# A change to a kernel

A Trainium2 kernel in Tile for eight cores. Each change is traced through the code before it is run; then its result is given, and at the end why.

## The reference

~~~python
import numpy as np
import jax
import jax.numpy as jnp
def _softmax(x, axis=-1):
    return jax.nn.softmax(x, axis=axis)
def _gelu(x):
    return jax.nn.gelu(x, approximate=True)
def _silu(x):
    return jax.nn.silu(x)
def _sigmoid(x):
    return jax.nn.sigmoid(x)
def _layernorm(x, axis=-1, eps=1e-5):
    m = jnp.mean(x, axis=axis, keepdims=True)
    v = jnp.var(x, axis=axis, keepdims=True)
    return (x - m) / jnp.sqrt(v + eps)
def _scatter_add(tgt, idx, src, axis=0):
    return tgt.at[idx].add(src)
def _segment_sum(src, seg, n):
    return jax.ops.segment_sum(src, seg, n)
kernel_name = 'mk_adj_preln_d1_adj_128_a03a24'
def setup_float32(seed: int = 0):
    np.random.seed(seed)
    _w = jnp.asarray
    def _rec_inputs():
        import jax
        import jax.numpy as jnp
        _gk = jax.random.key(0)
        x = -0.000929 + 1 * jax.random.normal(jax.random.fold_in(_gk, 1), (8192, 128), jnp.float32)
        _a = jax.random.bernoulli(jax.random.fold_in(_gk, 2), 0.000976562, (8192, 8192))
        _a = jnp.logical_or(_a, jnp.eye(8192, dtype=bool))
        _af = _a.astype(jnp.float32)
        _af = _af * jax.random.uniform(jax.random.fold_in(_gk, 3), (8192, 8192), jnp.float32, 0.05, 1e+09)
        adj = _af
        return x, adj
    x, adj = _rec_inputs()
    def _L0_gnn_setup():
        import jax, jax.numpy as jnp
        import numpy as np
        N, F_IN, F_OUT, H = (8192, 128, 128, 4)
        NEG = -1000000000.0
        key = jax.random.key(0)
        k1, k2, k3, k4, k5 = jax.random.split(key, 5)
        x = jax.random.normal(k1, (N, F_IN), dtype=jnp.float32)
        edge = jax.random.uniform(k2, (N, N)) < 0.05
        mask = jnp.where(edge, 0.0, NEG).astype(jnp.float32)
        def xavier(k, shape, fan_in, fan_out):
            lim = float(np.sqrt(6.0 / (fan_in + fan_out)))
            return jax.random.uniform(k, shape, minval=-lim, maxval=lim, dtype=jnp.float32)
        W = xavier(k3, (H, F_IN, F_OUT), F_IN, F_OUT)
        a_src = xavier(k4, (H, F_OUT), F_OUT, 1)
        a_tgt = xavier(k5, (H, F_OUT), F_OUT, 1)
        return {'x': x, 'mask': mask, 'W': W, 'a_src': a_src, 'a_tgt': a_tgt}
    _L0_gnn_all = _L0_gnn_setup()
    _L0_gnn_in = {k: v for k, v in _L0_gnn_all.items() if k in ('W', 'a_src', 'a_tgt', )}
    del _L0_gnn_all
    return {
        "x": x,
        "adj": adj,
        "L0_gnn_W": _L0_gnn_in["W"],
        "L0_gnn_a_src": _L0_gnn_in["a_src"],
        "L0_gnn_a_tgt": _L0_gnn_in["a_tgt"],
    }
def reference_float32(x, adj, L0_gnn_W, L0_gnn_a_src, L0_gnn_a_tgt):
    import jax
    import jax.numpy as jnp
    def _L0_gnn_ref(x, mask, W, a_src, a_tgt):
        import jax, jax.numpy as jnp
        import numpy as np
        N, F_IN, F_OUT, H = (8192, 128, 128, 4)
        NEG = -1000000000.0
        proj = jnp.einsum('nf,hfo->hno', x, W)
        s_src = jnp.einsum('hno,ho->hn', proj, a_src)
        s_tgt = jnp.einsum('hno,ho->hn', proj, a_tgt)
        scores = jax.nn.leaky_relu(s_src[:, :, None] + s_tgt[:, None, :], negative_slope=0.2)
        attn = jax.nn.softmax(mask[None, :, :] + scores, axis=1)
        vals = jnp.einsum('hij,hjo->hio', attn, proj)
        vals = vals + x[None, :, :]
        vals = jax.nn.elu(vals)
        return vals.mean(axis=0)
    h = jnp.maximum(_layernorm(x, axis=-1), 0.0)
    x = x + _L0_gnn_ref(h, adj, L0_gnn_W, L0_gnn_a_src, L0_gnn_a_tgt)
    return x
_drawn_inputs = setup_float32
def setup_float32(seed=0):
    import zlib
    import numpy as np
    out = dict(_drawn_inputs(seed))
    spreads = {}
    factors = {}
    for name, (base, spread) in spreads.items():
        noise = np.random.default_rng([zlib.crc32(name.encode()), seed]).standard_normal(out[name].shape)
        drawn = base * np.exp(spread * noise) if base else spread * noise
        out[name] = jnp.asarray(drawn.astype(out[name].dtype))
    for name, factor in factors.items():
        out[name] = (out[name] * factor).astype(out[name].dtype)
    return out
def setup_inputs():
    return {k: jnp.asarray(v).astype(jnp.bfloat16) for k, v in setup_float32(0).items()}
def reference(**inputs):
    out = reference_float32(**{k: v.astype(jnp.float32) for k, v in inputs.items()})
    return jax.tree.map(lambda v: v.astype(jnp.bfloat16), out)
~~~

## The kernel

This version passes the check below.

~~~python
from contextlib import ExitStack
from concourse import mybir, masks
import concourse.bass as bass
from concourse.kernels.custom_comms.mesh import tile_mesh_allgather_device
dt = mybir.dt
AF = mybir.ActivationFunctionType
ALU = mybir.AluOpType
AX = mybir.AxisListType
GROUPS = [list(range(8))]
NC = 8
RT = 8
H = 4
BW = 112
SW = 64
def input_shard_spec():
    rows = ("core_a", "core_b", "hbm")
    return {"x": (rows, None), "adj": (rows, None)}
SIZES = ((8,) * 8, (16,) * 4, (16,) * 4, (16, 16, 16, 8, 4, 4))
SEND = 3
RECV = 8
NMAX = 16
BIG = 6.0e4
KINDS = ("PQVQPQVQVQPQVQQV", "VPVVVQVPVVVVVPVV")
def kind(h, j):
    return KINDS[min(h, 1)][j % 16]
def kernel(tc, ins, outs):
    nc = tc.nc
    f32, bf, f16 = dt.float32, dt.bfloat16, dt.float16
    x, adj = ins["x"], ins["adj"]
    Wd, asd, atd = ins["L0_gnn_W"], ins["L0_gnn_a_src"], ins["L0_gnn_a_tgt"]
    out = outs[0]
    with (
        tc.sbuf_pool(name="const", bufs=1) as cp,
        tc.sbuf_pool(name="work", bufs=2) as wp,
        tc.psum_pool(name="xps", bufs=3) as xp,
        tc.psum_pool(name="accps", bufs=1) as accp,
        ExitStack() as stack,
    ):
        prostack = ExitStack()
        pr = prostack.enter_context(tc.sbuf_pool(name="pro", bufs=1))
        xj = pr.tile([128, RT, 128], bf, name="xj")
        xo = cp.tile([128, RT, 128], bf, name="xo")
        wsb = cp.tile([128, H, 128], bf, name="wsb")
        abc = pr.tile([128, 2 * H, 128], bf, name="abc")
        nc.sync.dma_start(out=xj[:], in_=x[:, :].rearrange("(b p) f -> p b f", p=128))
        nc.scalar.dma_start(out=wsb[:], in_=Wd[:, :, :].rearrange("h f o -> f h o"))
        nc.scalar.dma_start(out=abc[:, 0:H, :], in_=asd[:, :].unsqueeze(0).to_broadcast([128, H, 128]))
        nc.scalar.dma_start(out=abc[:, H:2 * H, :], in_=atd[:, :].unsqueeze(0).to_broadcast([128, H, 128]))
        nc.sync.dma_start(out=xo[:], in_=x[:, :].rearrange("(p b) f -> p b f", p=128))
        adjt = [cp.tile([128, 10, 1024], bf, name=f"adj{k}") for k in range(2)]
        def load_adj(g):
            t = adjt[g % 2]
            c = g % NC
            cols = slice(c * 1024, c * 1024 + 1024)
            for hf in range(2):
                r0 = hf * 512
                nc.sync.dma_start(
                    out=t[0:BW, hf * 5:hf * 5 + 4, :],
                    in_=adj[r0:r0 + 448, cols].rearrange("(b p) j -> p b j", p=BW),
                )
                nc.sync.dma_start(out=t[0:SW, hf * 5 + 4, :], in_=adj[r0 + 448:r0 + 512, cols])
            return t
        idf = pr.tile([128, 128], f32, name="idf")
        idb = cp.tile([128, 128], bf, name="idb")
        idh = cp.tile([128, 128], f16, name="idh")
        ones = pr.tile([128, 128], f32, name="ones")
        masks.make_identity(nc, idf[:])
        nc.vector.tensor_copy(out=idb[:], in_=idf[:])
        nc.vector.tensor_copy(out=idh[:], in_=idf[:])
        nc.vector.memset(ones[:], 1.0)
        onesb = pr.tile([1, 1024], bf, name="onesb")
        nc.vector.memset(onesb[:], 1.0)
        for k in range(2):
            nc.scalar.dma_start(out=adjt[k][BW:BW + 1, :, :], in_=onesb[:].unsqueeze(1).to_broadcast([1, 10, 1024]))
            for q in (4, 9):
                nc.scalar.dma_start(out=adjt[k][SW:SW + 1, q, :], in_=onesb[:])
        aug = cp.tile([128, H, 2, 512], bf, name="aug")
        nc.gpsimd.memset(aug[:], 0.0)
        nc.gpsimd.tensor_copy(
            out=aug[0:BW, :, :, 0:448].rearrange("p h s (b k) -> p (h s) b k", b=4),
            in_=idb[0:BW, 0:BW].unsqueeze(1).unsqueeze(1).to_broadcast([BW, 2 * H, 4, BW]),
        )
        nc.gpsimd.tensor_copy(
            out=aug[0:SW, :, :, 448:512].rearrange("p h s k -> p (h s) k"),
            in_=idb[0:SW, 0:SW].unsqueeze(1).to_broadcast([SW, 2 * H, SW]),
        )
        hpay = cp.tile([128, 1024], bf, name="hpay")
        stpay = cp.tile([128, 64], f32, name="stpay")
        pay0 = hpay[:]
        bst = pr.tile([128, RT, 6], f32, name="bst")
        mv = pr.tile([128, RT, 2], f32, name="mv")
        rstd = pr.tile([128, RT], f32, name="rstd")
        hn = pr.tile([128, RT, 128], bf, name="hn")
        for b in range(RT):
            nc.vector.bn_stats(out=bst[:, b, :], in_=xj[:, b, :])
        for b in range(RT):
            nc.vector.bn_aggr(out=mv[:, b, :], in_=bst[:, b, :])
        nc.vector.tensor_scalar(out=rstd[:], in0=mv[:, :, 1], scalar1=1e-5, scalar2=None, op0=ALU.add)
        nc.scalar.activation(rstd[:], rstd[:], AF.Sqrt)
        nc.vector.reciprocal(out=rstd[:], in_=rstd[:])
        warm = pr.tile([128, 1], f32, name="warm")
        nc.scalar.activation(warm[:], rstd[:, 0:1], AF.Exp, scale=0.0)
        for b in range(RT):
            nc.vector.tensor_scalar(out=hn[:, b, :], in0=xj[:, b, :], scalar1=mv[:, b, 0:1], scalar2=rstd[:, b:b + 1], op0=ALU.subtract, op1=ALU.mult)
        nc.vector.tensor_scalar(out=pay0, in0=hn[:].rearrange("p b f -> p (b f)"), scalar1=0.0, scalar2=None, op0=ALU.max)
        prod = pr.tile([128, H, 128], f32, name="prod")
        wst = pr.tile([128, 2 * H], f32, name="wst")
        wstb = pr.tile([128, 2 * H], bf, name="wstb")
        for k in range(2):
            nc.vector.tensor_tensor(out=prod[:], in0=wsb[:], in1=abc[:, k * H:(k + 1) * H, :], op=ALU.mult)
            nc.vector.tensor_reduce(out=wst[:, k * H:(k + 1) * H], in_=prod[:], op=ALU.add, axis=AX.X)
        nc.vector.tensor_copy(out=wstb[:], in_=wst[:])
        wrep = cp.tile([128, H, 128], bf, name="wrep")
        nc.vector.tensor_copy(out=wrep[:], in_=wst[:, 0:H].unsqueeze(2).to_broadcast([128, H, 128]))
        hT = cp.tile([128, 1024], bf, name="hT")
        hTp = xp.tile([128, 1024], bf, name="X")
        for b in range(RT):
            nc.tensor.transpose(hTp[:, b * 128:b * 128 + 128], pay0[:, b * 128:b * 128 + 128], idb[:])
        nc.vector.tensor_copy(out=hT[:], in_=hTp[:])
        stp = xp.tile([128, RT, 2 * H], f32, name="X")
        for b in range(RT):
            nc.tensor.matmul(stp[:, b, :], hT[:, b * 128:b * 128 + 128], wstb[:], start=(b == 0), stop=True, skip_group_check=True)
        nc.vector.tensor_copy(out=stpay[:], in_=stp[:].rearrange("p b k -> p (b k)"))
        all0 = cp.tile([128, NC, 1024], bf, name="all0")
        allst = cp.tile([128, NC, 64], f32, name="allst")
        tile_mesh_allgather_device(tc, allst[:], stpay[:], "R p f -> S p R f", replica_groups=GROUPS, stream="st")
        tile_mesh_allgather_device(tc, all0[:], hpay[:], "R p f -> S p R f", replica_groups=GROUPS, stream="h")
        s08 = {}
        smx = cp.tile([128, H], f32, name="smx")
        def score_row(h):
            sp = xp.tile([128, 1024], f32, name="X")
            for hf in range(2):
                nc.tensor.matmul(sp[:, hf * 512:hf * 512 + 512], wrep[:, h, :], hT[:, hf * 512:hf * 512 + 512])
            s08[h] = wp.tile([128, 1024], f16, name="s08")
            srow = wp.tile([1, 2, 512], bf, name="srow")
            nc.scalar.activation(srow[0:1, :, :].rearrange("p s k -> p (s k)"), sp[0:1, :], AF.Copy, scale=0.2)
            nc.vector.tensor_reduce(out=smx[:, h:h + 1], in_=sp[:], op=ALU.max, axis=AX.X)
            nc.vector.tensor_scalar(out=s08[h][:], in0=sp[:], scalar1=0.8, scalar2=BIG, op0=ALU.mult, op1=ALU.min)
            nc.sync.dma_start(out=aug[BW:BW + 1, h, :, 0:448], in_=srow[:, :, 0:448])
            nc.sync.dma_start(out=aug[SW:SW + 1, h, :, 448:512], in_=srow[:, :, 448:512])
        score_row(0)
        NJ = NC * RT
        nthr = cp.tile([128, H, NJ], f32, name="nthr")
        base = cp.tile([128, H, NJ], f32, name="base")
        def thresholds(c0, c1, h):
            n = (c1 - c0) * RT
            js = slice(c0 * RT, c1 * RT)
            tcol = allst[:, c0:c1, :].rearrange("p r (b k) -> p r b k", k=2 * H)[:, :, :, H + h]
            zt = wp.tile([128, NC, RT], f32, name="zt", bufs=1)
            z = zt[:, c0:c1, :]
            nv = nthr[:, h, js].rearrange("p (r b) -> p r b", b=RT)
            bv = base[:, h, js].rearrange("p (r b) -> p r b", b=RT)
            nc.vector.tensor_scalar(out=nv, in0=tcol, scalar1=-0.8, scalar2=BIG, op0=ALU.mult, op1=ALU.min)
            nc.vector.tensor_scalar(out=nv, in0=nv, scalar1=-BIG, scalar2=None, op0=ALU.max)
            nc.vector.tensor_scalar(out=z, in0=tcol, scalar1=smx[:, h:h + 1], scalar2=None, op0=ALU.add)
            nc.vector.scalar_tensor_tensor(out=z, in0=z, scalar=0.2, in1=z, op0=ALU.mult, op1=ALU.max)
            nc.vector.tensor_tensor(out=bv, in0=tcol, in1=z, op=ALU.subtract)
        thresholds(0, 1, 0)
        prostack.close()
        wtp = stack.enter_context(tc.sbuf_pool(name="wts", bufs=29, reuse_waits="tile"))
        amax = cp.tile([128, NJ], f32, name="amax")
        racc = cp.tile([128, 1024], f32, name="racc")
        def col_max(g, t):
            c = g % NC
            t1 = wp.tile([128, 4, 1024], bf, name="t1", bufs=1)
            def fold(o, i0, i1):
                return lambda: nc.vector.tensor_tensor(out=o, in0=i0, in1=i1, op=ALU.max)
            yield fold(t1[0:BW, 0:2, :], t[0:BW, 0:2, :], t[0:BW, 2:4, :])
            yield fold(t1[0:BW, 2:4, :], t[0:BW, 5:7, :], t[0:BW, 7:9, :])
            yield fold(t1[0:BW, 0:2, :], t1[0:BW, 0:2, :], t1[0:BW, 2:4, :])
            yield fold(t1[0:BW, 0, :], t1[0:BW, 0, :], t1[0:BW, 1, :])
            yield fold(t1[0:SW, 0, :], t1[0:SW, 0, :], t[0:SW, 4, :])
            yield fold(t1[0:SW, 0, :], t1[0:SW, 0, :], t[0:SW, 9, :])
            tp = []
            def flip():
                tp.append(xp.tile([128, RT, BW], bf, name="X"))
                for b in range(RT):
                    nc.tensor.transpose(tp[0][:, b, :], t1[0:BW, 0, b * 128:b * 128 + 128], idb[0:BW, 0:BW])
            yield flip
            js = slice(c * RT, c * RT + RT)
            yield lambda: nc.vector.tensor_reduce(out=amax[:, js], in_=tp[0][:], op=ALU.max, axis=AX.X)
        def open_group(h, j0, n):
            js = slice(j0, j0 + n)
            bias = wp.tile([128, NMAX], f32, name="bias", bufs=4)
            pay = wp.tile([128, 2, n], f32, name="pay", bufs=4)
            nc.vector.tensor_tensor(out=bias[:, 0:n], in0=base[:, h, js], in1=amax[:, js], op=ALU.subtract)
            nc.vector.tensor_tensor(out=pay[:, 0, :], in0=amax[:, js], in1=base[:, h, js], op=ALU.subtract)
            return bias, pay
        def tile_y(h, j):
            y = wp.tile([128, 1024], f16, name="y", bufs=6)
            eng = nc.vector if kind(h, j) == "Q" else nc.gpsimd
            eng.tensor_scalar(out=y[:], in0=s08[h][:], scalar1=nthr[:, h, j:j + 1], scalar2=None, op0=ALU.max)
            return y
        def fill(h, j, t, y):
            jt = j % RT
            X = xp.tile([128, 1024], f32, name="X")
            if y is not None:
                for hf in range(2):
                    nc.tensor.matmul(X[:, hf * 512:hf * 512 + 512], idh[:], y[:, hf * 512:hf * 512 + 512], start=True, stop=True, skip_group_check=True)
            for hf in range(2):
                for b in range(5):
                    k, n = (BW + 1, BW) if b < 4 else (SW + 1, SW)
                    o = hf * 512 + b * BW
                    nc.tensor.matmul(
                        X[:, o:o + n], t[0:k, hf * 5 + b, jt * 128:jt * 128 + 128], aug[0:k, h, hf, b * BW:b * BW + n],
                        start=(y is None and b == 0), stop=True, skip_group_check=True,
                    )
            return X
        def weigh(h, j, X, y, bias, pay, q):
            kd = kind(h, j)
            w = wtp.tile([128, 1024], bf, name="w")
            src = X
            if kd == "V":
                src = wp.tile([128, 1024], f32, name="xv", bufs=3)
                nc.vector.scalar_tensor_tensor(out=src[:], in0=s08[h][:], scalar=nthr[:, h, j:j + 1], in1=X[:], op0=ALU.max, op1=ALU.add)
            nc.scalar.activation(w[:], src[:], AF.Exp, bias=bias[:, q:q + 1], accum_out=pay[:, 1, q:q + 1])
            return w
        def send(n, pay):
            ev = wp.tile([128, NC, 2, n], f32, name="ev", bufs=4)
            tile_mesh_allgather_device(
                tc, ev[:].rearrange("p r k q -> p r (k q)"), pay[:].rearrange("p k a -> p (k a)"),
                "R p f -> S p R f", replica_groups=GROUPS, stream="l",
            )
            return ev
        def receive(n, pay, ev):
            mx = wp.tile([128, NMAX], f32, name="mx")
            d = wp.tile([128, NC + 1, NMAX], f32, name="d")
            el = wp.tile([128, NC, NMAX], f32, name="el")
            lg = wp.tile([128, NMAX], f32, name="lg")
            cc = wp.tile([128, NMAX], f32, name="cc", bufs=4)
            nc.vector.tensor_reduce(out=mx[:, 0:n], in_=ev[:, :, 0, :].rearrange("p r q -> p q r"), op=ALU.max, axis=AX.X)
            nc.vector.tensor_tensor(out=d[:, 0:NC, 0:n], in0=ev[:, :, 0, :], in1=mx[:, 0:n].unsqueeze(1).to_broadcast([128, NC, n]), op=ALU.subtract)
            nc.vector.tensor_tensor(out=d[:, NC, 0:n], in0=pay[:, 0, :], in1=mx[:, 0:n], op=ALU.subtract)
            nc.scalar.activation(d[:, :, 0:n], d[:, :, 0:n], AF.Exp)
            def rest():
                nc.vector.tensor_tensor(out=el[:, :, 0:n], in0=d[:, 0:NC, 0:n], in1=ev[:, :, 1, :], op=ALU.mult)
                nc.vector.tensor_reduce(out=lg[:, 0:n], in_=el[:, :, 0:n].rearrange("p r q -> p q r"), op=ALU.add, axis=AX.X)
                nc.vector.reciprocal(out=lg[:, 0:n], in_=lg[:, 0:n])
                nc.vector.tensor_tensor(out=cc[:, 0:n], in0=lg[:, 0:n], in1=d[:, NC, 0:n], op=ALU.mult)
            return cc, rest
        def scale(eng, j, cc, q):
            c, jt = divmod(j, RT)
            hc = wp.tile([128, 128], bf, name="hc", bufs=8)
            eng.tensor_scalar(
                out=hc[:], in0=all0[:, c, jt * 128:jt * 128 + 128],
                scalar1=cc[:, q:q + 1], scalar2=1.0, op0=ALU.mult, op1=ALU.mult,
            )
            return hc
        acc = {}
        def main(h, j, hcq, w):
            if h not in acc:
                acc[h] = accp.tile([128, 1024], f32, name="acc")
            for hf in range(2):
                nc.tensor.matmul(
                    acc[h][:, hf * 512:hf * 512 + 512], hcq[:], w[:, hf * 512:hf * 512 + 512],
                    start=(j == 0), stop=(j == NJ - 1),
                )
        def finish(h):
            z = wp.tile([128, 1024], bf, name="z", bufs=1)
            nc.vector.tensor_copy(out=z[:], in_=acc[h][:])
            v = xp.tile([128, RT, 128], f32, name="X")
            for b in range(RT):
                zb = z[:].rearrange("f (p b) -> f b p", b=RT)
                hb = hT[:].rearrange("f (p b) -> f b p", b=RT)
                nc.tensor.matmul(v[:, b, :], zb[:, b, :], wsb[:, h, :], start=(b % 4 == 0), stop=True, skip_group_check=True)
                nc.tensor.matmul(v[:, b, :], hb[:, b, :], idb[:], start=False, stop=True, skip_group_check=True)
            vf = v[:].rearrange("p b o -> p (b o)")
            mn = wp.tile([128, 1024], f32, name="mn", bufs=1)
            nc.vector.tensor_scalar(out=mn[:], in0=vf, scalar1=0.0, scalar2=None, op0=ALU.min)
            nc.scalar.activation(mn[:], mn[:], AF.Exp)
            if h == 0:
                nc.vector.scalar_tensor_tensor(out=racc[:], in0=vf, scalar=0.0, in1=mn[:], op0=ALU.max, op1=ALU.add)
            else:
                nc.vector.scalar_tensor_tensor(out=mn[:], in0=vf, scalar=0.0, in1=mn[:], op0=ALU.max, op1=ALU.add)
                nc.vector.tensor_tensor(out=racc[:], in0=racc[:], in1=mn[:], op=ALU.add)
        groups = []
        for h in range(H):
            j0 = 0
            for n in SIZES[h]:
                groups.append((h, j0, n))
                j0 += n
        order = [(h, j) for h in range(H) for j in range(NJ)]
        at = {0: load_adj(0), 1: load_adj(1)}
        for op in col_max(0, at[0]):
            op()
        thresholds(1, NC, 0)
        ys = {}
        def want_y(k):
            if k < len(order) and kind(*order[k]) != "V":
                ys[k] = tile_y(*order[k])
        gof, first = {}, {}
        for gi, (h, j0, n) in enumerate(groups):
            first[len(gof)] = gi
            for q in range(n):
                gof[len(gof)] = (gi, q)
        events = {}
        def when(k, f):
            events.setdefault(k, []).append(f)
        opened, todo, bg = {}, [], []
        K = len(order)
        def end_group(gi, k):
            h, j0, n = groups[gi]
            bias, pay, ws = opened[gi]
            got = {}
            def do_send():
                got["ev"] = send(n, pay)
            def do_receive():
                got["cc"], got["rest"] = receive(n, pay, got["ev"])
            def do_rest():
                got["rest"]()
                todo.extend((h, j0 + i, got["cc"], i, ws[i]) for i in range(n))
            last = gi == len(groups) - 1
            when(k + (0 if last else SEND), do_send)
            when(k + RECV, do_receive)
            when(k + RECV + 2, do_rest)
        def drain(n, eng):
            for _ in range(min(n, len(todo))):
                h, j, cc, q, w = todo.pop(0)
                main(h, j, scale(eng, j, cc, q), w)
                if j == NJ - 1:
                    if h < H - 1:
                        finish(h)
        with tc.manual_schedule(engines={mybir.EngineType.PE, mybir.EngineType.DVE, mybir.EngineType.Activation}):
            for k in range(5):
                want_y(k)
            for k, (h, j) in enumerate(order):
                gi, q = gof[k]
                g = h * NC + j // RT
                if k in first:
                    _, j0, n = groups[first[k]]
                    opened[gi] = open_group(h, j0, n) + ([],)
                bias, pay, ws = opened[gi]
                if h == 0 and j % RT == 3 and g + 1 < NC:
                    bg += list(col_max(g + 1, at[g + 1]))
                if h + 1 < H and j == 40:
                    bg.append(lambda h=h: score_row(h + 1))
                    bg.append(lambda h=h: thresholds(0, NC, h + 1))
                want_y(k + 5)
                for _ in range(2):
                    if bg:
                        bg.pop(0)()
                y = ys.pop(k, None)
                X = fill(h, j, at[g], y if kind(h, j) != "V" else None)
                ws.append(weigh(h, j, X, y, bias, pay, q))
                if q == groups[gi][2] - 1:
                    end_group(gi, k)
                if j % RT == RT - 1 and g + 2 < H * NC:
                    at[g + 2] = load_adj(g + 2)
                for f in events.pop(k, []):
                    f()
                drain(1 if len(todo) <= 17 else 2, nc.gpsimd)
            for kk in sorted(events):
                for f in events[kk]:
                    f()
            drain(len(todo), nc.vector)
            finish(H - 1)
        stack.close()
        fp = stack.enter_context(tc.sbuf_pool(name="finp", bufs=1, reuse_waits="tile"))
        res = cp.tile([128, 1024], bf, name="res")
        nc.vector.tensor_scalar(out=racc[:], in0=racc[:], scalar1=0.25, scalar2=-1.0, op0=ALU.mult, op1=ALU.add)
        nc.vector.tensor_tensor(out=res[:], in0=racc[:], in1=xo[:].rearrange("p b f -> p (b f)"), op=ALU.add)
        fin = fp.tile([128, NC, 1024], bf, name="fin")
        tile_mesh_allgather_device(tc, fin[:], res[:], "R p f -> S p R f", replica_groups=GROUPS)
        nc.sync.dma_start(out=out[:, :].rearrange("(r p b) f -> p r (b f)", r=NC, p=128), in_=fin[:])
~~~

## The check

Each version is built for the chip and then run in the instruction-level simulator with its race detector on. The run must end, and the outputs must be finite and agree with the reference within bounds. A version can fail by a data race, a semaphore race, a deadlock, NaN or inf, wrong values, a read of memory that it has not written, or a refusal by the build. The simulator fills memory that was never written with NaN and refuses most reads of bytes that still belong to an earlier tile. Tile gives a tile its slot at its first write; tiles of one tag take their slots in the order in which the code first writes them, while other ready work may be reordered; a deadlock over slots is found when the kernel is built.

## Change 1, to the kernel above

~~~diff
--- before.py
+++ after.py
@@ -20,7 +20,7 @@
 RECV = 8
 NMAX = 16
 BIG = 6.0e4
-KINDS = ("PQVQPQVQVQPQVQQV", "VPVVVQVPVVVVVPVV")
+KINDS = ("PQVQVQVPVQVQVPVQ", "VVPVVVVPVVVVPVVV")
 def kind(h, j):
     return KINDS[min(h, 1)][j % 16]
 def kernel(tc, ins, outs):
@@ -70,10 +70,12 @@
         nc.vector.memset(ones[:], 1.0)
         onesb = pr.tile([1, 1024], bf, name="onesb")
         nc.vector.memset(onesb[:], 1.0)
+        warm = pr.tile([1, 1], f32, name="warm")
+        nc.scalar.activation(warm[:], ones[0:1, 0:1], AF.Exp)
         for k in range(2):
-            nc.scalar.dma_start(out=adjt[k][BW:BW + 1, :, :], in_=onesb[:].unsqueeze(1).to_broadcast([1, 10, 1024]))
+            nc.sync.dma_start(out=adjt[k][BW:BW + 1, :, :], in_=onesb[:].unsqueeze(1).to_broadcast([1, 10, 1024]))
             for q in (4, 9):
-                nc.scalar.dma_start(out=adjt[k][SW:SW + 1, q, :], in_=onesb[:])
+                nc.sync.dma_start(out=adjt[k][SW:SW + 1, q, :], in_=onesb[:])
         aug = cp.tile([128, H, 2, 512], bf, name="aug")
         nc.gpsimd.memset(aug[:], 0.0)
         nc.gpsimd.tensor_copy(
@@ -95,11 +97,10 @@
             nc.vector.bn_stats(out=bst[:, b, :], in_=xj[:, b, :])
         for b in range(RT):
             nc.vector.bn_aggr(out=mv[:, b, :], in_=bst[:, b, :])
+        half = pr.tile([128, RT], f32, name="half")
+        nc.gpsimd.memset(half[:], -0.5)
         nc.vector.tensor_scalar(out=rstd[:], in0=mv[:, :, 1], scalar1=1e-5, scalar2=None, op0=ALU.add)
-        nc.scalar.activation(rstd[:], rstd[:], AF.Sqrt)
-        nc.vector.reciprocal(out=rstd[:], in_=rstd[:])
-        warm = pr.tile([128, 1], f32, name="warm")
-        nc.scalar.activation(warm[:], rstd[:, 0:1], AF.Exp, scale=0.0)
+        nc.gpsimd.tensor_tensor(out=rstd[:], in0=rstd[:], in1=half[:], op=ALU.pow)
         for b in range(RT):
             nc.vector.tensor_scalar(out=hn[:, b, :], in0=xj[:, b, :], scalar1=mv[:, b, 0:1], scalar2=rstd[:, b:b + 1], op0=ALU.subtract, op1=ALU.mult)
         nc.vector.tensor_scalar(out=pay0, in0=hn[:].rearrange("p b f -> p (b f)"), scalar1=0.0, scalar2=None, op0=ALU.max)
@@ -126,7 +127,6 @@
         tile_mesh_allgather_device(tc, allst[:], stpay[:], "R p f -> S p R f", replica_groups=GROUPS, stream="st")
         tile_mesh_allgather_device(tc, all0[:], hpay[:], "R p f -> S p R f", replica_groups=GROUPS, stream="h")
         s08 = {}
-        smx = cp.tile([128, H], f32, name="smx")
         def score_row(h):
             sp = xp.tile([128, 1024], f32, name="X")
             for hf in range(2):
@@ -134,7 +134,6 @@
             s08[h] = wp.tile([128, 1024], f16, name="s08")
             srow = wp.tile([1, 2, 512], bf, name="srow")
             nc.scalar.activation(srow[0:1, :, :].rearrange("p s k -> p (s k)"), sp[0:1, :], AF.Copy, scale=0.2)
-            nc.vector.tensor_reduce(out=smx[:, h:h + 1], in_=sp[:], op=ALU.max, axis=AX.X)
             nc.vector.tensor_scalar(out=s08[h][:], in0=sp[:], scalar1=0.8, scalar2=BIG, op0=ALU.mult, op1=ALU.min)
             nc.sync.dma_start(out=aug[BW:BW + 1, h, :, 0:448], in_=srow[:, :, 0:448])
             nc.sync.dma_start(out=aug[SW:SW + 1, h, :, 448:512], in_=srow[:, :, 448:512])
@@ -142,6 +141,10 @@
         NJ = NC * RT
         nthr = cp.tile([128, H, NJ], f32, name="nthr")
         base = cp.tile([128, H, NJ], f32, name="base")
+        smx = cp.tile([128, H], f32, name="smx")
+        nc.vector.tensor_reduce(
+            out=smx[:], in_=allst[:].rearrange("p r (b k) -> p k (r b)", k=2 * H)[:, 0:H, :], op=ALU.max, axis=AX.X,
+        )
         def thresholds(c0, c1, h):
             n = (c1 - c0) * RT
             js = slice(c0 * RT, c1 * RT)
@@ -157,7 +160,7 @@
             nc.vector.tensor_tensor(out=bv, in0=tcol, in1=z, op=ALU.subtract)
         thresholds(0, 1, 0)
         prostack.close()
-        wtp = stack.enter_context(tc.sbuf_pool(name="wts", bufs=29, reuse_waits="tile"))
+        wtp = stack.enter_context(tc.sbuf_pool(name="wts", bufs=28, reuse_waits="tile"))
         amax = cp.tile([128, NJ], f32, name="amax")
         racc = cp.tile([128, 1024], f32, name="racc")
         def col_max(g, t):
@@ -223,20 +226,16 @@
             )
             return ev
         def receive(n, pay, ev):
-            mx = wp.tile([128, NMAX], f32, name="mx")
-            d = wp.tile([128, NC + 1, NMAX], f32, name="d")
-            el = wp.tile([128, NC, NMAX], f32, name="el")
+            d = wp.tile([128, NC, NMAX], f32, name="d")
             lg = wp.tile([128, NMAX], f32, name="lg")
             cc = wp.tile([128, NMAX], f32, name="cc", bufs=4)
-            nc.vector.tensor_reduce(out=mx[:, 0:n], in_=ev[:, :, 0, :].rearrange("p r q -> p q r"), op=ALU.max, axis=AX.X)
-            nc.vector.tensor_tensor(out=d[:, 0:NC, 0:n], in0=ev[:, :, 0, :], in1=mx[:, 0:n].unsqueeze(1).to_broadcast([128, NC, n]), op=ALU.subtract)
-            nc.vector.tensor_tensor(out=d[:, NC, 0:n], in0=pay[:, 0, :], in1=mx[:, 0:n], op=ALU.subtract)
+            nc.vector.tensor_tensor(out=d[:, :, 0:n], in0=ev[:, :, 0, :], in1=pay[:, 0, :].unsqueeze(1).to_broadcast([128, NC, n]), op=ALU.subtract)
+            nc.vector.tensor_scalar(out=d[:, :, 0:n], in0=d[:, :, 0:n], scalar1=30.0, scalar2=None, op0=ALU.min)
             nc.scalar.activation(d[:, :, 0:n], d[:, :, 0:n], AF.Exp)
             def rest():
-                nc.vector.tensor_tensor(out=el[:, :, 0:n], in0=d[:, 0:NC, 0:n], in1=ev[:, :, 1, :], op=ALU.mult)
-                nc.vector.tensor_reduce(out=lg[:, 0:n], in_=el[:, :, 0:n].rearrange("p r q -> p q r"), op=ALU.add, axis=AX.X)
-                nc.vector.reciprocal(out=lg[:, 0:n], in_=lg[:, 0:n])
-                nc.vector.tensor_tensor(out=cc[:, 0:n], in0=lg[:, 0:n], in1=d[:, NC, 0:n], op=ALU.mult)
+                nc.vector.tensor_tensor(out=d[:, :, 0:n], in0=d[:, :, 0:n], in1=ev[:, :, 1, :], op=ALU.mult)
+                nc.vector.tensor_reduce(out=lg[:, 0:n], in_=d[:, :, 0:n].rearrange("p r q -> p q r"), op=ALU.add, axis=AX.X)
+                nc.vector.reciprocal(out=cc[:, 0:n], in_=lg[:, 0:n])
             return cc, rest
         def scale(eng, j, cc, q):
             c, jt = divmod(j, RT)
@@ -257,22 +256,29 @@
                 )
         def finish(h):
             z = wp.tile([128, 1024], bf, name="z", bufs=1)
-            nc.vector.tensor_copy(out=z[:], in_=acc[h][:])
-            v = xp.tile([128, RT, 128], f32, name="X")
-            for b in range(RT):
-                zb = z[:].rearrange("f (p b) -> f b p", b=RT)
-                hb = hT[:].rearrange("f (p b) -> f b p", b=RT)
-                nc.tensor.matmul(v[:, b, :], zb[:, b, :], wsb[:, h, :], start=(b % 4 == 0), stop=True, skip_group_check=True)
-                nc.tensor.matmul(v[:, b, :], hb[:, b, :], idb[:], start=False, stop=True, skip_group_check=True)
-            vf = v[:].rearrange("p b o -> p (b o)")
-            mn = wp.tile([128, 1024], f32, name="mn", bufs=1)
-            nc.vector.tensor_scalar(out=mn[:], in0=vf, scalar1=0.0, scalar2=None, op0=ALU.min)
-            nc.scalar.activation(mn[:], mn[:], AF.Exp)
+            e = wp.tile([128, 1024], f32, name="e", bufs=1)
+            rv = wp.tile([128, 1024], f32, name="rv", bufs=1)
+            yield lambda: nc.vector.tensor_copy(out=z[:], in_=acc[h][:])
+            def project():
+                v = xp.tile([128, RT, 128], f32, name="X")
+                for b in range(RT):
+                    zb = z[:].rearrange("f (p b) -> f b p", b=RT)
+                    hb = hT[:].rearrange("f (p b) -> f b p", b=RT)
+                    nc.tensor.matmul(v[:, b, :], zb[:, b, :], wsb[:, h, :], start=(b % 4 == 0), stop=True, skip_group_check=True)
+                    nc.tensor.matmul(v[:, b, :], hb[:, b, :], idb[:], start=False, stop=True, skip_group_check=True)
+                vf = v[:].rearrange("p b o -> p (b o)")
+                nc.vector.tensor_scalar(out=e[:], in0=vf, scalar1=0.0, scalar2=None, op0=ALU.min)
+                nc.vector.tensor_scalar(out=rv[:], in0=vf, scalar1=0.0, scalar2=None, op0=ALU.max)
+                nc.scalar.activation(e[:], e[:], AF.Exp)
+            yield project
+            eng = nc.gpsimd if h < H - 1 else nc.vector
             if h == 0:
-                nc.vector.scalar_tensor_tensor(out=racc[:], in0=vf, scalar=0.0, in1=mn[:], op0=ALU.max, op1=ALU.add)
+                yield lambda: eng.tensor_tensor(out=racc[:], in0=e[:], in1=rv[:], op=ALU.add)
             else:
-                nc.vector.scalar_tensor_tensor(out=mn[:], in0=vf, scalar=0.0, in1=mn[:], op0=ALU.max, op1=ALU.add)
-                nc.vector.tensor_tensor(out=racc[:], in0=racc[:], in1=mn[:], op=ALU.add)
+                def add():
+                    eng.tensor_tensor(out=racc[:], in0=racc[:], in1=rv[:], op=ALU.add)
+                    eng.tensor_tensor(out=racc[:], in0=racc[:], in1=e[:], op=ALU.add)
+                yield add
         groups = []
         for h in range(H):
             j0 = 0
@@ -312,14 +318,13 @@
             last = gi == len(groups) - 1
             when(k + (0 if last else SEND), do_send)
             when(k + RECV, do_receive)
-            when(k + RECV + 2, do_rest)
+            when(k + RECV + 1, do_rest)
         def drain(n, eng):
             for _ in range(min(n, len(todo))):
                 h, j, cc, q, w = todo.pop(0)
                 main(h, j, scale(eng, j, cc, q), w)
-                if j == NJ - 1:
-                    if h < H - 1:
-                        finish(h)
+                if j == NJ - 1 and h < H - 1:
+                    bg[0:0] = list(finish(h))
         with tc.manual_schedule(engines={mybir.EngineType.PE, mybir.EngineType.DVE, mybir.EngineType.Activation}):
             for k in range(5):
                 want_y(k)
@@ -336,7 +341,7 @@
                     bg.append(lambda h=h: score_row(h + 1))
                     bg.append(lambda h=h: thresholds(0, NC, h + 1))
                 want_y(k + 5)
-                for _ in range(2):
+                for _ in range(2 if h == 0 and j < 56 else 1):
                     if bg:
                         bg.pop(0)()
                 y = ys.pop(k, None)
@@ -348,12 +353,13 @@
                     at[g + 2] = load_adj(g + 2)
                 for f in events.pop(k, []):
                     f()
-                drain(1 if len(todo) <= 17 else 2, nc.gpsimd)
+                drain(1 if len(todo) <= 17 and K - k > 24 else 2, nc.gpsimd)
             for kk in sorted(events):
                 for f in events[kk]:
                     f()
-            drain(len(todo), nc.vector)
-            finish(H - 1)
+                drain(len(todo), nc.vector)
+            for op in finish(H - 1):
+                op()
         stack.close()
         fp = stack.enter_context(tc.sbuf_pool(name="finp", bufs=1, reuse_waits="tile"))
         res = cp.tile([128, 1024], bf, name="res")
~~~

### Trace

1. Hunks, in order.
 - KINDS: two new 16-letter strings, which alter tags `y` and `xv`.
 - Ones rows of `adjt`: DMAs move from the scalar queue to sync. `warm` becomes [1,1], an Exp of `ones`.
 - `rstd`: Sqrt and reciprocal become a gpsimd `ALU.pow` with new tile `half` = -0.5.
 - `smx`: made from `allst`, no longer from `sp` in `score_row`.
 - `wts`: 29 to 28 slots.
 - `receive`: `mx` and `el` go, `d` shrinks to NC rows, min 30, reciprocal straight into `cc`.
 - `finish`: a generator of three ops, with `e` and `rv` for `mn`; the adds on gpsimd for h < H - 1.
 - `do_rest` at k+9; `drain` queues `finish` in `bg`; `bg` pops once late; drain rate 2 in the last 24 steps; tail drained per event.

2. KINDS. Both strings have 16 letters. `want_y` skips V and `fill` gets `y=None` for V, so `start=(y is None and b == 0)` opens each 512-column bank. `want_y(k+5)` comes before `ys.pop(k)`, so at most 6 `y` tiles live, equal to `bufs=6`. No letter is without a branch.

3. Ones rows. They write partition 112 of all ten chunks and partition 64 of chunks 4 and 9. `load_adj` writes partitions 0-111 of the four-chunk parts and 0-63 of chunks 4 and 9, so no bytes are shared. The readers (`t[0:k, ...]`, k = 113 or 65) are fills that Tile orders by tracked tiles. `onesb` and `ones` are memset in the lines above. `warm` is only written.

4. `rstd`. `half` is memset before its read; the pow is in place on [128,8] fp32 SBUF, all operands in SBUF, which GpSimd may touch. Value: (var+1e-5)^-0.5, the same quantity as before. Is pow legal there? The Trainium skill does not say which ALU ops `tensor_tensor` takes on that engine. This stays a residual risk of a build refusal, not a shown fault.

5. `smx`. View "p r (b k) -> p k (r b)": strides r=64, b=8, 8 of b, so 8*8=64 and (r b) merges into one step. Slice 0:H is the a_src half, as `wst[:, 0:H]` is; output [128,4]. Is it a maximum over all rows? No: only the 64 rows sharing partition p. Does that matter? `smx` enters only `base`, a shift per column. `bias = base - amax` and `pay[0] = amax - base` are negatives of each other, so the shift cancels in w*cc. `allst` is the same on all cores. Scores are of order 1 (weights about 0.12, 128 inputs), so the exponent may exceed 0 by a few units; exp stays far from overflow in fp32 and bf16. `smx` is written before `thresholds(0, 1, 0)`, its first reader. Harmless.

6. `receive`. cc = 1/sum_r l_r*exp(M_r - M_own), algebraically the old exp(M_own-mx)/sum. M_r reaches 1e9, so the clamp at 30 decides: exp(30) is 1e13, times l about 1e3, finite. A core below by more than 30 gets cc near 1e-13 where the old value was 0; negligible. A difference of -1e9 gives 0. The own term has d=0 and l>0 because `amax` is the max of the core's own rows, so no reciprocal of 0. `pay[:, 0, :]` broadcast is [128,NC,n], matching. `d` columns 0:n are all written before Exp, multiply and reduce.

7. Space. Per partition: removed `mn` 4096, `mx` 128, `el` 1024, `d` 128; added `e`+`rv` 8192: +2816. One w slot less: -2048. Net +768. Full sum: const 85024, work 59776, wts 28*2048=57344, together 202144 against about 208 KiB usable. That leaves about 10,700, with any buffer of the allgather helper not printed. PSUM: X 3*2 banks + acc 2 = 8, unchanged.

8. w slots. A 16-group at steps a..a+15: rest at a+24, its first main at a+24, one per step. Tile m is consumed at m+24, so `weigh(m+28)` comes later: at most 25 live against 28. Head 0 groups of 8: rest at a+16, lag 16. Head 0's last group 56..63 drains 72..79, next group 64..79 drains 88..103, then 104: no backlog. Tail: 208..223 at two per step from 232; 224..239 from 248 to 255. At the loop's end 240..255 are live, 16. The leftover events are 256, 259, 260, 263, 264, each rest followed by its drain. No slot shortage.

9. `acc`, one slot, and the deferred copy. Could `main(h+1, 0)` precede the z copy? Head 0's j=63 drains at step 79; the copy pops at 80; `main(1,0)` is at 88. Head 1's last drains at 151, the copy is at the front of `bg` and pops in step 152 before `fill`; `main(2,0)` follows in the drain of 152. Head 2: 215, copy at 216, `main(3,0)` at 216 after it. The margin is one step twice, yet the order holds. In none of these drains is a pair taken, as `len(todo)` is at most 16 and K-k is above 24.

10. `bg` rate. `col_max` has 8 ops added at j=3, two per step: done at j=6, before `open_group` at j=8; the last batch, j=51, ends at 54, under 56. Scores and thresholds: j=40 and 41 for h≥1, with `finish` done by j=18 or j=26; first needed at j=61 by `want_y`. Met.

11. `finish` pieces. `list(finish(h))` binds h, z, e, rv per call; first writes occur when the lambdas run, in order. `project` writes one X; banks open at b=0 and b=4 with `start`, and both readers plus Exp follow. gpsimd reads only `e`, `rv`, `racc` in SBUF, never `v`. h=0 writes `racc` before any add reads it. `e` reuse a head later is ordered through Tile's tracked tiles. max+exp(min) is unchanged; the final -1.0 still matches.

12. Weighing. The riskiest access is `main(2,0)` into the sole `acc` slot, closed by `bg[0:0] = list(finish(h))` with the pop ahead of the drain. What remains is the legality of pow and unseen helper space. A pass is the forecast.

Verdict before the run: it passes the check (chance of passing: 80 in 100).

### Result

The version passed the check.

## Why change 1 passed

A near version produced NaN or inf:

~~~text
concourse.bass_interp.WorkerFailure: Worker process crashed during simulation: 1 (exit code 1), 2 (exit code 1), 3 (exit code 1), 4 (exit code 1)
Worker 1 raised bass_rust.NonfiniteError: dt.float32@d_607_set:[[128, 128], [16, 8], [1, 8]]_acted has 1998 nonfinite elements, 24.3896484375%
(The other workers' errors are in this exception's `raised`, and on stderr.)
~~~

From that version to this one:

~~~diff
--- before.py
+++ after.py
@@ -231,7 +231,8 @@
             cc = wp.tile([128, NMAX], f32, name="cc", bufs=4)
             nc.vector.tensor_tensor(out=d[:, :, 0:n], in0=ev[:, :, 0, :], in1=pay[:, 0, :].unsqueeze(1).to_broadcast([128, NC, n]), op=ALU.subtract)
+            nc.vector.tensor_scalar(out=d[:, :, 0:n], in0=d[:, :, 0:n], scalar1=30.0, scalar2=None, op0=ALU.min)
             nc.scalar.activation(d[:, :, 0:n], d[:, :, 0:n], AF.Exp)
             def rest():
-                nc.vector.scalar_tensor_tensor(out=d[:, :, 0:n], in0=d[:, :, 0:n], scalar=1e30, in1=ev[:, :, 1, :], op0=ALU.min, op1=ALU.mult)
+                nc.vector.tensor_tensor(out=d[:, :, 0:n], in0=d[:, :, 0:n], in1=ev[:, :, 1, :], op=ALU.mult)
                 nc.vector.tensor_reduce(out=lg[:, 0:n], in_=d[:, :, 0:n].rearrange("p r q -> p q r"), op=ALU.add, axis=AX.X)
                 nc.vector.reciprocal(out=cc[:, 0:n], in_=lg[:, 0:n])
@@ -267,13 +268,15 @@
                     nc.tensor.matmul(v[:, b, :], hb[:, b, :], idb[:], start=False, stop=True, skip_group_check=True)
                 vf = v[:].rearrange("p b o -> p (b o)")
-                nc.scalar.activation(e[:], vf, AF.Exp)
+                nc.vector.tensor_scalar(out=e[:], in0=vf, scalar1=0.0, scalar2=None, op0=ALU.min)
                 nc.vector.tensor_scalar(out=rv[:], in0=vf, scalar1=0.0, scalar2=None, op0=ALU.max)
+                nc.scalar.activation(e[:], e[:], AF.Exp)
             yield project
+            eng = nc.gpsimd if h < H - 1 else nc.vector
             if h == 0:
-                yield lambda: nc.vector.scalar_tensor_tensor(out=racc[:], in0=e[:], scalar=1.0, in1=rv[:], op0=ALU.min, op1=ALU.add)
+                yield lambda: eng.tensor_tensor(out=racc[:], in0=e[:], in1=rv[:], op=ALU.add)
             else:
                 def add():
-                    nc.vector.scalar_tensor_tensor(out=rv[:], in0=e[:], scalar=1.0, in1=rv[:], op0=ALU.min, op1=ALU.add)
-                    (nc.gpsimd if h < H - 1 else nc.vector).tensor_tensor(out=racc[:], in0=racc[:], in1=rv[:], op=ALU.add)
+                    eng.tensor_tensor(out=racc[:], in0=racc[:], in1=rv[:], op=ALU.add)
+                    eng.tensor_tensor(out=racc[:], in0=racc[:], in1=e[:], op=ALU.add)
                 yield add
         groups = []
~~~

The easiest place to break is the new normaliser. `receive` now subtracts this core's own `pay[:, 0, :]` from every core's `ev[:, :, 0, :]`, so the difference is no longer bounded above by zero, as subtracting the old `mx` made it. `adj` entries reach 1e9, while Exp overflows fp32 near 88.

The line `scalar1=30.0, scalar2=None, op0=ALU.min` stands before the Exp and caps it at about 1.07e13. Where no peer leads by more than 30, cc is exact. Where one leads further, cc is tiny instead of 0. The own difference is 0, so the reciprocal has a positive sum.

The near version lacks that line and clamps later, with `scalar=1e30` inside `rest`. Its message names `d`, shape 128 by 8 by 8 with row step 16, that is `d[:, :, 0:n]` with n = 8 and NMAX = 16. The suffix `acted` points to the activation's output, and 1998 of 8192 is the printed 24.39%. The deciding rule comes from the message: the simulator refuses a non-finite activation result, so a clamp after the Exp comes too late.

Whether the near version is harmful on a chip is not run; in the code its later min would likely turn inf into 1e30. The `e` edits put a min before another Exp, but this message does not name `e`.

The trace in hindsight. The forecast was right, and step 6 decided it: it saw differences of 1e9 and let the clamp at 30 close them. The recount agrees: 59776 bytes of work tiles and 202144 in all; 25 live `w` tiles against 28; drains 136..151 then the copy at 152, and 200..215 then 216; `finish` done by j=18 or j=26. Step 12 gave first place to `main(2,0)` and left the clamp out of its summary, although the clamp is the line that the near run tests. Steps 4 and 7 rested on unseen matter; the result settles that the build accepts `ALU.pow` in `nc.gpsimd.tensor_tensor` and that the allgather helper's buffers fit.

To carry over. When a softmax merge replaces the shared maximum by each core's own, check that the difference is clamped before the Exp: this simulator stops at the Exp's non-finite output, even when a later min would bound it.
